# A change to a kernel

A Trainium2 kernel in raw Bass for eight cores. Each change is traced through the code before it is run; then its result is given, and at the end why.

## The inputs

From the reference program:

~~~python
kernel_name = 'mk_adaln_d1_jaxref_1024_5c5384'
~~~

The reference program's inputs, by name, type and shape, before any split over the cores:

~~~text
L0_attn_x: float32 [8, 4096, 1024]
L0_attn_W_qkv: float32 [1024, 3072]
L0_attn_b_qkv: float32 [3072]
L0_attn_ln_w: float32 [1024]
L0_attn_ln_b: float32 [1024]
L0_ffn_router_w: float32 [1024, 4]
L0_ffn_router_b: float32 [4]
L0_ffn_load_balancer: float32 [4]
L0_ffn_sw_w1: float32 [1024, 4096]
L0_ffn_sw_w3: float32 [1024, 4096]
L0_ffn_sw_w2: float32 [4096, 1024]
L0_ffn_me_eq_w: float32 [1024, 1024]
L0_ffn_me_eq_b: float32 [1024]
L0_ffn_me_wv: float32 [1024, 1024]
L0_ffn_me_bv: float32 [1024]
L0_ffn_me_wo: float32 [1024, 1024]
L0_ffn_me_bo: float32 [1024]
L0_ffn_me_c1w: float32 [1024, 2048]
L0_ffn_me_c1b: float32 [2048]
L0_ffn_me_c2w: float32 [2048, 1024]
L0_ffn_me_c2b: float32 [1024]
L0_ffn_ce_syn_w: float32 [1024, 1024]
L0_ffn_ce_syn_b: float32 [1024]
L0_ffn_ce_wv: float32 [1024, 1024]
L0_ffn_ce_bv: float32 [1024]
L0_ffn_ce_wo: float32 [1024, 1024]
L0_ffn_ce_bo: float32 [1024]
L0_ffn_ce_n1g: float32 [1024]
L0_ffn_ce_n1b: float32 [1024]
L0_ffn_ce_f1w: float32 [1024, 2048]
L0_ffn_ce_f1b: float32 [2048]
L0_ffn_ce_f2w: float32 [2048, 1024]
L0_ffn_ce_f2b: float32 [1024]
L0_ffn_ce_n2g: float32 [1024]
L0_ffn_ce_n2b: float32 [1024]
L0_ffn_ce_gen_w: float32 [1024, 1024]
L0_ffn_ce_gen_b: float32 [1024]
L0_ffn_ml_w1: float32 [1024, 4096]
L0_ffn_ml_b1: float32 [4096]
L0_ffn_ml_w2: float32 [4096, 1024]
L0_ffn_ml_b2: float32 [1024]
L0_c: float32 [8, 1024]
L0_wmod: float32 [1024, 6144]
~~~

## The kernel

This version passes the check below. Parts that the changes do not touch are left out, as marked.

~~~python
import contextlib
import itertools
import numpy as np
import ml_dtypes
import concourse.bass as bass
import concourse.mybir as mybir
from concourse.bass_utils import run_bass_kernel_spmd
F32 = mybir.dt.float32
BF16 = mybir.dt.bfloat16
AF = mybir.ActivationFunctionType
ALU = mybir.AluOpType
B, T, D = 8, 4096, 1024
NQ = 4
TQ = T // NQ
FC = D // 128
EPS = 1e-5
SCALE = 1.0 / 512.0
RINV = 1.0 / 1024.0
# ... lines 19 to 22 left out
V_BQ, V_BK, V_BV = 16, 17, 18
# ... lines 24 to 26 left out
DC_CAPL, DC_CBPL, DC_GA, DC_GB, DC_GW, DC_GB2 = 0, 8, 16, 24, 32, 40
NSLOT = 8
SLOT = 2048
STEPS = 48
class Counts:
    def __init__(self):
        self.now = {}
        self.value = {}
        self.counting = True
    def sig(self, sem, key=None, by=1):
        self.now[sem] = self.now.get(sem, 0) + by
        if key is not None:
            self.value[sem, key] = self.now[sem]
        return by
    def at(self, sem, key):
        return self.value.get((sem, key), 1) if self.counting else self.value[sem, key]
    def rewind(self):
        self.now = {}
        self.counting = False
class Nothing:
    def _same(self, *a, **k):
        return self
    wait_ge = then_inc = matmul = transpose = activation = dma_start = _same
# ... lines 50 to 56 stand in the diff
def build_nc():
    nc = bass.Bass("TRN2", target_bir_lowering=False)
    din = {}
    def dt_in(name, shape, dtype=F32):
        din[name] = nc.dram_tensor(name, shape, dtype, kind="ExternalInput").ap()
        return din[name]
    x_in = dt_in("x_fm", [D, T])
    c_in = dt_in("c_fm", [128, FC])
    for nm, n in SLOTS.items():
        dt_in(nm, [n, 128, SLOT])
    for nm in WHOLE:
        dt_in(nm, [128, 8192])
    router_in = dt_in("router", [128, 32])
    rb_in = dt_in("rb", [1, 4])
    lb_in = dt_in("lb", [1, 4])
    vecs_in = dt_in("vecs_fm", [128, 27, 8])
    bvrow_in = dt_in("bvrow", [1, D])
    ones_in = dt_in("ones_bf", [128, 128], BF16)
    ident_in = dt_in("ident", [128, 128])
    mask_in = dt_in("mask", [128, 384])
    hot_in = dt_in("hot", [4, 512], BF16)
    fused_sc = {nm: nc.dram_tensor(nm + "_sc", [n, 128, SLOT], BF16, kind="Internal").ap()
                for nm, n in FUSED.items()}
    x1_sc = nc.dram_tensor("x1_sc", [8, 128, 4096], F32, kind="Internal").ap()
    h2_sc = nc.dram_tensor("h2_sc", [8, 128, 4096], BF16, kind="Internal").ap()
# ... lines 82 to 85 left out
    with es:
# ... lines 87 to 103 left out
        vecs = sbt("vecs_s", [128, 27, 8])
        modc = sbt("modc", [128, 48])
        dcols = sbt("dcols", [128, 48])
        gsign = sbt("gsign", [128, 4, 8])
        ones = sbt("ones_s", [128, 128], BF16)
        sums = sbt("sums", [128, 128], BF16)
        ident = sbt("ident_s", [128, 128])
        identb = sbt("identb", [128, 128], BF16)
        mask = sbt("mask_s", [128, 384])
        hot = sbt("hot_s", [4, 512], BF16)
        w4 = sbt("w4", [4, 1024], BF16)
        routw = sbt("routw", [128, 8, 4], BF16)
# ... lines 116 to 122 left out
        epsc = sbt("epsc", [128, 1])
        cfm = sbt("cfm", [128, FC])
        silc = sbt("silc", [128, FC], BF16)
        bhl = sbt("bhl", [128, 8, 8, 2], BF16)
        bcol = sbt("bcol", [128, 8, 8])
        wkb = sbt("wkb", [128, 8], BF16)
# ... lines 129 to 135 stand in the diff
        S = {n: es.enter_context(nc.semaphore(n)) for n in names}
        C = Counts()
        acc = accs[:, :].rearrange("p (fc t) -> p fc t", t=1024)
        hbuf = hbufs[:, :].rearrange("p (fc t) -> p fc t", t=1024)
        u = us[:, :].rearrange("p (k t) -> p k t", t=1024)
        xh = xzs[:, :].rearrange("p (fc t) -> p fc t", t=512)
        z = xzs[:, :].bitcast(BF16).rearrange("p (fc t) -> p fc t", t=1024)
        acc16 = accs[:, :].bitcast(BF16)
        rrow, rrbf = wq[0:1, 0:8], stmp[0:1, 0, 0:8]
        bvrow, bvrbf = gtmp[0:1, :, :], grow[0:1, 0, :]
# ... lines 146 to 149 left out
        kT, synL, mwo = matrix(acc16[:, 0:8192]), matrix(acc16[:, 8192:16384]), matrix(acc16[:, 8192:16384])
        cwv, e1t = matrix(us[:, 0:8192]), matrix(us[:, 0:8192])
        f1t, e2t = matrix(us[:, 8192:16384]), matrix(us[:, 8192:16384])
        mwv = matrix(hbufs[:, :])
        whole = {"kT": kT, "cwv": cwv, "synL": synL, "mwv": mwv, "mwo": mwo}
        image = {"m0": images(hbufs[:, :], 4), "m2": images(acc16[:, 0:8192], 4),
                 "m1": images(acc16[:, 0:16384], 8)}
        ckc, b2c, t1c, t1m, t2m, bqk = [bcol[:, i, :] for i in range(6)]
        c0c = bcol[:, 6, 0:1]
        BHL = {"bk": 0, "bq": 1, "bqk": 2, "bs": 3, "t1c": 4, "be": 5, "t1m": 6, "t2m": 7}
        def half(n):
            return slice(n * 512, (n + 1) * 512)
        loads, ringpos = [], {}
        bank_of = {}
# ... lines 164 to 184 left out
        def tensor(t):
            turn = {"F": 0, "A": 0}
            frees = {}
            def claim(i, key):
                bank_of[key] = i
# ... lines 190 to 192 left out
                return P[i]
            def take(kind, key, evac):
                i = turn[kind] % 4 if kind == "F" else 4 + turn[kind] % 2
                turn[kind] += 1
                p = claim(i, key)
                frees[i] = (evac, key)
                return p
            def weights(key, n):
                if C.counting:
                    ringpos[key] = sum(1 for k in loads if k[1] not in WHOLE)
                    loads.append(key)
                t.wait_ge(wsem(key), wcount(key))
# ... lines 205 to 213 stand in the diff
                    m = t.matmul(p[:, cols], lhs(k), rhs(k), start=k == 0, stop=k == n - 1)
                m.then_inc(S["mm"], C.sig("mm", key))
            def stat(key, fc, mean_rhs, sq_rhs, bm, bq):
                if fc == 0:
                    claim(bm, key + ("mean",))
                    claim(bq, key + ("meansq",))
                t.matmul(P[bm][:], sums[:], mean_rhs, start=fc == 0, stop=fc == 7)
                t.matmul(P[bq][:], sums[:], sq_rhs, start=fc == 0, stop=fc == 7).then_inc(
                    S["mm"], C.sig("mm", key + ("stat", fc)))
            def attention(hh):
                held = {}
                for s in range(STEPS):
# ... lines 226 to 233 left out
                    if 13 <= s <= 16:
# ... lines 235 to 255 left out
                        if s == 16:
                            key = (hh, "keyb")
                            t.wait_ge(S["dve"], C.at("dve", "wkb16"))
# ... lines 259 to 306 left out
            def modulation(first, last):
                for mc in range(first, last):
                    if mc % 2 == 0:
                        w = weights((0, "wmod", mc // 2), 256)
                    key = ("mod", mc)
                    off = (mc % 2) * 128
                    group(take("F", key, "dve"), lambda k: w[:, k, off:off + 128],
# ... lines 314 to 330 stand in the diff
                            for c in range(4):
                                mt = t.matmul(p[:, c * 128:(c + 1) * 128],
# ... lines 333 to 346 stand in the diff
            def column(key, tiles, src, nout):
                t.wait_ge(S["dve"], C.at("dve", ("hl", src)))
                p = take("F", key, "dve")
                for m in range(nout):
                    lw = tiles(m)
                    for k in range(8):
                        mt = t.matmul(p[:, 2 * m:2 * m + 2], lw[k], bhl[:, BHL[src], k, :],
                                      start=k == 0, stop=k == 7)
# ... lines 355 to 404 stand in the diff
                if q + 1 < NQ:
                    work = itertools.chain(attention(2 * q + 2), attention(2 * q + 3))
                def router(k):
                    if k == 1:
                        key = (q, "logits")
                        p = take("F", key, "dve")
                        t.wait_ge(S["routw"], 16)
                        for t8 in range(8):
                            for kc in range(8):
                                m = t.matmul(p[:, t8 * 4:(t8 + 1) * 4],
                                             hbuf[:, kc, t8 * 128:(t8 + 1) * 128], routw[:, kc, :],
                                             start=kc == 0, stop=kc == 7)
                        m.then_inc(S["mm"], C.sig("mm", key))
                    if k == 12:
                        t.wait_ge(S["dve"], C.at("dve", (q, "wq", 3)))
                        for n in range(2):
                            key = (q, "w4", n)
                            p = take("F", key, "dve")
                            for i in range(4):
                                t8 = 4 * n + i
                                m = t.transpose(p[0:4, i * 128:(i + 1) * 128],
                                                wq[:, t8 * 4:(t8 + 1) * 4], ident[:])
                            m.then_inc(S["mm"], C.sig("mm", key))
                    if 14 <= k <= 21:
                        e, n = (k - 14) // 2, k % 2
                        key = (q, "grow", e, n)
                        p = take("F", key, "act")
                        t.wait_ge(S["dve"], C.at("dve", (q, "w4", n)))
                        t.matmul(p[:], hot[:, e * 128:(e + 1) * 128], w4[:, half(n)], start=True,
                                 stop=True).then_inc(S["mm"], C.sig("mm", key))
                def e0_hidden(part):
                    for c in range(16):
                        if c % 2 == 0:
                            i = part * 8 + c // 2
# ... lines 439 to 444 stand in the diff
                                      lambda k: hbuf[:, k, half(n)], key)
                            if c % 2 == 1 and n == 1:
                                release((q, "w1", i))
                                release((q, "w3", i))
                            if part == 0:
                                router(2 * c + n)
                            next(work, None)
                def out_stage(nm, part, last_hidden):
                    for fc in range(8):
                        w = weights((q, nm, part * 8 + fc), 128)
                        for n in range(2):
                            key = (q, nm, part, fc, n)
                            p = take("F", key, "dve")
                            for k in range(16):
                                if fc == 0 and k in (0, 8, 14, 15):
                                    sem, hid = last_hidden
                                    c = {0: 7, 8: 13, 14: 14, 15: 15}[k]
                                    t.wait_ge(S[sem], C.at(sem, (q, hid, part, c, n)))
# ... lines 463 to 468 left out
                def project(nm, nchunks, rhs, evac, first, between):
                    for c in range(nchunks):
# ... lines 471 to 473 left out
                        for n in range(2):
                            key = (q, nm, first // 8, c, n)
                            group(take("F", key, evac), lambda k: w[:, k, off:off + 128],
                                  lambda k: rhs[:, k, half(n)], key)
# ... lines 478 to 480 left out
                def norm_stat(nm, fc):
                    for n in range(2):
                        sem = "act" if nm == "n2" else "dve"
                        t.wait_ge(S[sem], C.at(sem, (q, nm, "sq", fc, n)))
                        bm, bq = (6, 7) if n == 0 else (4, 5)
                        stat((q, nm, n), fc, z[:, fc, half(n)], sq[:, (2 * fc + n) % 4, :], bm, bq)
# ... lines 487 to 493 stand in the diff
                for left in work:
                    pass
                def stats_behind(nm):
                    def between(c):
                        if c:
# ... lines 499 to 507 left out
                project("m2", 8, hbuf, "act", 0, stats_behind("n1"))
                project("m1", 16, hbuf, "act", 0, last_stat("n1"))
# ... lines 510 to 535 left out
        def scalar(s):
            def sig(key):
                return C.sig("act", key)
# ... lines 539 to 545 left out
            def attention(hh):
                for st in range(STEPS):
                    if st <= 3:
                        s.wait_ge(S[f"xload{st}"], 16 * (hh + 1))
# ... lines 550 to 554 left out
                    if st == 5:
                        s.wait_ge(S["mm"], C.at("mm", (hh, "ln1", "stat", 7)))
                        s.activation(var[:, 0, :], P[6][:], AF.Square).then_inc(
# ... lines 558 to 560 left out
                    if 9 <= st <= 12:
                        if st == 9 and hh:
                            s.wait_ge(S["h2st"], 16 * hh)
                        for fc in (2 * st - 18, 2 * st - 17):
                            s.wait_ge(S["dve"], C.at("dve", (hh, "ln1", "mul", fc)))
                            s.activation(hA[:, fc, :], xb[:, fc % 4, :], AF.Identity,
                                         bias=modc[:, fc:fc + 1],
                                         scale=dcols[:, DC_CAPL + fc:DC_CAPL + fc + 1]).then_inc(
                                S["act"], sig((hh, "h1", fc)))
                    if 13 <= st <= 16:
                        if st == 13 and hh == 0:
                            s.wait_ge(S["dve"], C.at("dve", ("ck", 1)))
                        for i in (2 * st - 26, 2 * st - 25):
                            s.wait_ge(S["mm"], C.at("mm", (hh, "k", i)))
                            for first, cnt, slot in segments(hh):
                                s.activation(kring[:, slot:slot + cnt, i, :],
# ... lines 577 to 579 left out
                                             AF.Identity, bias=ckc[:, i:i + 1]).then_inc(
                                    S["act"], sig((hh, "k", i)))
                    if 20 <= st <= 23:
                        for dc in (2 * st - 40, 2 * st - 39):
                            s.wait_ge(S["mm"], C.at("mm", (hh, "o", dc)))
                            s.activation(hA[:, dc, :], P[bank_of[hh, "o", dc]][:], AF.Copy).then_inc(
                                S["act"], sig((hh, "o", dc)))
                    if st == 26:
                        s.wait_ge(S["mm"], C.at("mm", (hh, "lna", "stat", 7)))
                        s.activation(var[:, 0, :], P[6][:], AF.Square).then_inc(
                            S["act"], sig((hh, "lna", "msq")))
                        s.activation(meanb[:, 0, :], P[6][:], AF.Copy).then_inc(
# ... lines 592 to 603 left out
                    if st == 39:
                        s.wait_ge(S["mm"], C.at("mm", (hh, "ln2", "stat", 7)))
                        s.activation(var[:, 0, :], P[6][:], AF.Square).then_inc(
                            S["act"], sig((hh, "ln2", "msq")))
                    if st == 41:
                        rstd_of((hh, "ln2"), 0)
                    if 43 <= st <= 46:
                        for fc in (2 * st - 86, 2 * st - 85):
                            s.wait_ge(S["dve"], C.at("dve", (hh, "ln2", "mul", fc)))
                            s.activation(hA[:, fc, :], xb[:, fc % 4, :], AF.Identity,
                                         bias=modc[:, 24 + fc:25 + fc],
# ... lines 615 to 622 stand in the diff
                        p = P[bank_of[key]][:]
                        if image_of is None:
                            out = image[nm][:, 2 * j:2 * j + 2, m, :]
                            p = p.rearrange("p (i n) -> p i n", n=256)
# ... lines 627 to 658 stand in the diff
                S["act"], sig(("gate", 1)))
            def ffn(q):
                work = iter(())
                if q + 1 < NQ:
                    work = itertools.chain(attention(2 * q + 2), attention(2 * q + 3))
                def router(k):
# ... lines 665 to 668 left out
                    if 14 <= k <= 21:
# ... lines 670 to 674 left out
                        s.activation(grow[:, e, half(n)], P[bank_of[key]][:], AF.Copy).then_inc(
                            S["act"], sig(key))
                def evac(key, out, func, bias):
                    s.wait_ge(S["mm"], C.at("mm", key))
                    s.activation(out, P[bank_of[key]][:], func, bias=bias).then_inc(
# ... lines 680 to 690 left out
                for part in range(2):
                    for c in range(16):
                        for n in range(2):
# ... lines 694 to 699 left out
                            s.activation(stmp[:, i % 4, :], P[bank_of[key]][:], AF.Silu).then_inc(
# ... lines 701 to 708 left out
                if q + 1 < NQ:
                    s.wait_ge(S["x1st"], 16 * (2 * q + 4))
# ... lines 711 to 738 left out
        def vector(v):
            def done(key):
                v.wait_ge(S["dve"], C.at("dve", key))
            def sig(key):
                return C.sig("dve", key)
            def attention(hh):
# ... lines 745 to 756 left out
                def variance(nm, after):
                    v.wait_ge(S["act"], C.at("act", (hh, nm, after)))
                    v.tensor_tensor(var[:, 0, :], P[7][:], var[:, 0, :], ALU.subtract).then_inc(
                        S["dve"], sig((hh, nm, "var")))
                for s in range(STEPS):
# ... lines 762 to 774 left out
                    if 13 <= s <= 16:
                        for i in (2 * s - 26, 2 * s - 25):
                            dv, tt = i // 4, i % 4
                            v.wait_ge(S["mm"], C.at("mm", (hh, "v", i)))
                            v.tensor_add(vring[:, ring6(hh, tt), half(dv)],
                                         P[bank_of[hh, "v", i]][:], bvrows[:, half(dv)]).then_inc(
                                S["dve"], sig((hh, "v", i)))
                    if s == 16:
                        v.wait_ge(S["mm"], C.at("mm", (hh, "keyb")))
                        for first, cnt, slot in segments(hh):
                            v.tensor_scalar(keyb[:, slot:slot + cnt],
                                            P[bank_of[hh, "keyb"]][:, first:first + cnt], c0c, None,
                                            ALU.add).then_inc(S["dve"], sig((hh, "keyb")))
                    if 17 <= s <= 19:
                        done((hh, "keyb"))
                        for j in (2 * s - 34, 2 * s - 33):
# ... lines 791 to 796 left out
                            v.scalar_tensor_tensor(sT[:, S_AT[j]:S_AT[j] + n],
                                                   P[bank_of[hh, "s", j]][:, 0:n],
                                                   keyb[:, slot:slot + 1], mask[:, o:o + n],
                                                   ALU.add, ALU.mult).then_inc(
# ... lines 801 to 810 left out
                    if 29 <= s <= 36:
# ... lines 812 to 820 left out
                        v.scalar_tensor_tensor(tmp, tmp, dcols[:, DC_GW + fc:DC_GW + fc + 1],
                                               rstd[:, 0, :], ALU.mult, ALU.mult).then_inc(
                            S["dve"], sig((hh, "x1 mul", fc)))
                        done((hh, "x1 mul", fc))
                        v.scalar_tensor_tensor(xh[:, fc, :], tmp,
                                               dcols[:, DC_GB2 + fc:DC_GB2 + fc + 1], xh[:, fc, :],
                                               ALU.add, ALU.add).then_inc(
# ... lines 828 to 833 left out
            def high_low(nm, src):
                hl = bhl[:, BHL[nm]]
                v.tensor_copy(hl[:, :, 0], src).then_inc(S["dve"], sig(("high", nm)))
                done(("high", nm))
                v.tensor_tensor(hl[:, :, 1], src, hl[:, :, 0], ALU.subtract).then_inc(
                    S["dve"], sig(("hl", nm)))
            def column(key, out, first, nout):
                v.wait_ge(S["mm"], C.at("mm", key))
                ps = P[bank_of[key]]
                if first is None:
                    v.tensor_copy(out, ps[:, 0:2 * nout:2]).then_inc(S["dve"], sig((key, "high")))
                else:
                    v.tensor_tensor(out, ps[:, 0:2 * nout:2], first, ALU.add).then_inc(
                        S["dve"], sig((key, "high")))
                done((key, "high"))
                v.tensor_tensor(out, ps[:, 1:2 * nout:2], out, ALU.add).then_inc(S["dve"], sig(key))
            def modulation(first, last):
                for mc in range(first, last):
                    v.wait_ge(S["mm"], C.at("mm", ("mod", mc)))
                    v.tensor_copy(modc[:, mc:mc + 1], P[bank_of["mod", mc]][:, 0:1]).then_inc(
                        S["dve"], sig(("mod", mc)))
                done(("mod", last - 1))
            def gate_column(gi, src0, dst):
                sgn, mag = gsign[:, 2 * gi, :], gsign[:, 2 * gi + 1, :]
                v.tensor_single_scalar(sgn, modc[:, src0:src0 + 8], 0.0, ALU.is_ge).then_inc(
                    S["dve"], sig(("ge", gi)))
                done(("ge", gi))
                v.tensor_scalar(sgn, sgn, 2.0, 1.0, ALU.mult, ALU.subtract).then_inc(
                    S["dve"], sig(("sgn", gi)))
                v.wait_ge(S["act"], C.at("act", ("gate", gi)))
                v.tensor_scalar_max(mag, mag, 0.25).then_inc(S["dve"], sig(("mag", gi)))
# ... lines 865 to 909 stand in the diff
                         vecs[:, V_LNW, :]).then_inc(S["dve"], sig("gw"))
# ... lines 911 to 944 stand in the diff
            gate_column(1, 40, DC_GB)
            def ffn(q):
                work = iter(())
                if q + 1 < NQ:
                    work = itertools.chain(attention(2 * q + 2), attention(2 * q + 3))
                waiting = []
                turn = {"gate": 0}
                def add_waiting():
                    key, g, fc, n = waiting.pop()
                    done(key)
                    v.scalar_tensor_tensor(acc[:, fc, half(n)], gtmp[:, g, :],
                                           dcols[:, DC_GB + fc:DC_GB + fc + 1], acc[:, fc, half(n)],
                                           ALU.mult, ALU.add).then_inc(
# ... lines 958 to 960 left out
                def gate(key, e, bias):
# ... lines 962 to 964 left out
                    if turn["gate"] == 0:
                        v.wait_ge(S["x1load"], 32 * (q + 1))
# ... lines 967 to 970 left out
                    if bias is None:
                        v.tensor_mul(gtmp[:, g, :], P[bank_of[key]][:], grow[:, e, half(n)]).then_inc(
                            S["dve"], sig(key))
                    else:
                        v.scalar_tensor_tensor(gtmp[:, g, :], P[bank_of[key]][:],
                                               vecs[:, bias, fc:fc + 1], grow[:, e, half(n)],
                                               ALU.add, ALU.mult).then_inc(S["dve"], sig(key))
# ... lines 978 to 980 left out
                    waiting.append((key, g, fc, n))
# ... lines 982 to 998 left out
                def router(k):
                    if k == 2:
                        v.wait_ge(S["mm"], C.at("mm", (q, "logits")))
                        for e in range(4):
                            v.tensor_scalar(lw(e), P[bank_of[q, "logits"]][:, e:32:4],
                                            rbl[:, e:e + 1], None, ALU.add).then_inc(
# ... lines 1005 to 1039 left out
                    if k == 13:
                        for n in range(2):
                            v.wait_ge(S["mm"], C.at("mm", (q, "w4", n)))
                            v.tensor_copy(w4[:, half(n)], P[bank_of[q, "w4", n]][0:4, :]).then_inc(
                                S["dve"], sig((q, "w4", n)))
                def norm(nm, c, g, b):
# ... lines 1046 to 1059 left out
                    if 4 <= c <= 11:
# ... lines 1061 to 1066 left out
                        for n in range(2):
                            done((q, nm, "mul", fc, n))
                            v.tensor_scalar(z[:, fc, half(n)], xb[:, (2 * fc + n) % 4, :],
                                            vecs[:, g, fc:fc + 1], vecs[:, b, fc:fc + 1],
                                            ALU.mult, ALU.add).then_inc(
                                S["dve"], sig((q, nm, "out", fc, n)))
                for part in range(2):
                    for c in range(16):
                        for n in range(2):
                            i = 2 * c + n
                            v.wait_ge(S["act"], C.at("act", (q, "u1", part, c, n)))
                            v.wait_ge(S["mm"], C.at("mm", (q, "u3", part, c, n)))
                            key = (q, "u", part, c, n)
                            v.tensor_mul(u[:, c, half(n)], stmp[:, i % 4, :],
                                         P[bank_of[q, "u3", part, c, n]][:]).then_inc(
# ... lines 1082 to 1089 left out
                for fc in range(8):
                    for n in range(2):
                        v.wait_ge(S["act"], C.at("act", (q, "m2", 0, fc, n)))
                        if fc >= 2:
                            v.wait_ge(S["mm"], C.at("mm", (q, "n1", n, "stat", fc - 2)))
                        v.tensor_mul(sq[:, (2 * fc + n) % 4, :], z[:, fc, half(n)],
                                     z[:, fc, half(n)]).then_inc(
# ... lines 1097 to 1100 left out
                for fc in range(8):
                    for n in range(2):
                        key = (q, "f2", 0, fc, n)
                        v.wait_ge(S["mm"], C.at("mm", key))
                        v.scalar_tensor_tensor(z[:, fc, half(n)], P[bank_of[key]][:],
                                               vecs[:, V_F2B, fc:fc + 1], z[:, fc, half(n)],
                                               ALU.add, ALU.add).then_inc(S["dve"], sig(key))
# ... lines 1108 to 1117 left out
        def gpsimd(g):
            g.dma_start(out=routw[:, :, :].rearrange("p k e -> p (k e)"), in_=router_in[:]).then_inc(
                S["routw"], 16)
            for key in loads:
                q, nm, j = key
                if nm in WHOLE:
                    if nm == "mwv":
                        g.wait_ge(S["m0st"], 16)
                    if nm == "mwo":
                        g.wait_ge(S["mm"], C.at("mm", ("m2", 1, 7)))
# ... lines 1128 to 1133 left out
                if nm in FUSED:
                    g.wait_ge(S[nm + "st"], 16)
                src = fused_sc[nm] if nm in FUSED else din[nm]
                o = (i % NSLOT) * SLOT
                g.dma_start(out=wring[:, o:o + SLOT], in_=src[j]).then_inc(
                    S[f"wslot{i % NSLOT}"], 16)
        def sync(y):
# ... lines 1141 to 1145 left out
            def attended(hh):
                y.wait_ge(S["dve"], C.at("dve", (hh, "x1", 7)))
                y.dma_start(out=x1_sc[hh], in_=xzs[:, :]).then_inc(S["x1st"], 16)
                if hh == 1 or hh % 2 == 0:
                    y.wait_ge(S["x1st"], 16 * (hh + 1))
                    for i in range(4):
                        y.wait_ge(S["dve"], C.at("dve", (hh, "ln2", "sub", 2 * i + 1)))
                        load_x(hh + 1, i)
# ... lines 1154 to 1180 stand in the diff
                if q + 1 < NQ:
                    attended(2 * q + 2)
                    attended(2 * q + 3)
                if q + 2 < NQ:
                    y.wait_ge(S["mm"], C.at("mm", (q, "gen", 0, 7, 1)))
                    for i in range(4):
# ... lines 1187 to 1193 stand in the diff
                                in_=acc[:, fc, :]).then_inc(S["ystore"], 16)
                y.wait_ge(S["ystore"], 128 * (q + 1))
                if q + 1 < NQ:
                    load_x1(q + 1)
        for program in (tensor, scalar, vector, gpsimd, sync):
            program(Nothing())
# ... lines 1200 to 1208 left out
def _columns(w, kc, n):
    w = np.asarray(w)
    r, c = w.shape
    b = w.reshape(r // (kc * 128), kc, 128, c // n, n).transpose(3, 0, 2, 1, 4)
    return np.ascontiguousarray(b).reshape(-1, 128, kc * n)
# ... lines 1214 to 1217 left out
def _host_inputs(inputs):
# ... lines 1219 to 1231 left out
    vecs = np.stack([np.asarray(r, dtype=np.float32) for r in vec_rows])
    vecs_fm = np.ascontiguousarray(vecs.reshape(27, 8, 128).transpose(2, 0, 1))
    p = np.arange(128)[:, None]
    i = np.arange(128)[None, :]
    mask = np.concatenate([i >= p, np.ones((128, 128), bool), i < p], axis=1)
    hot = np.zeros((4, 512), dtype=ml_dtypes.bfloat16)
    for e in range(4):
        hot[e, e * 128:(e + 1) * 128] = 1
    def whole(w):
        return _columns(w, 8, 1024)[0]
    shared = dict(
# ... lines 1243 to 1249 stand in the diff
        w1=_columns(f["sw_w1"], 8, 256), w3=_columns(f["sw_w3"], 8, 256), w2=_outputs(f["sw_w2"]),
        c2=_outputs(f["me_c2w"]), f1=_columns(f["ce_f1w"], 8, 256), f2=_outputs(f["ce_f2w"]),
        gen=_columns(f["ce_gen_w"], 8, 256), ml1=_columns(f["ml_w1"], 8, 256),
        ml2=_outputs(f["ml_w2"]), router=_columns(f["router_w"], 8, 4)[0],
        rb=f["router_b"].reshape(1, 4), lb=f["load_balancer"].reshape(1, 4),
        vecs_fm=vecs_fm, bvrow=np.ascontiguousarray(bqkv[2048:3072]).reshape(1, 1024),
        ones_bf=np.ones((128, 128), dtype=ml_dtypes.bfloat16),
        ident=np.eye(128, dtype=np.float32),
        mask=np.ascontiguousarray(mask.astype(np.float32) * np.float32(SCALE)), hot=hot,
    )
    in_maps = []
    for b in range(B):
        m = dict(shared)
        m["x_fm"] = np.ascontiguousarray(np.asarray(x[b]).T)
        m["c_fm"] = np.ascontiguousarray(np.asarray(c[b]).reshape(8, 128).T)
        in_maps.append(m)
# ... lines 1266 to 1274 left out
~~~

## The check

Each version is built for the chip and then run in the instruction-level simulator with its race detector on. The run must end, and the outputs must be finite and agree with the reference within bounds. A version can fail by a data race, a semaphore race, a deadlock, NaN or inf, wrong values, a read of memory that it has not written, or a refusal by the build. The simulator fills memory that was never written with NaN and refuses most reads of bytes that still belong to an earlier tile. The race detector takes semaphore waits and drains, with what follows from them, as order. Queue order serves between TensorE's matmuls and transposes, except in the row-tile case below; on another engine it does not order a compute instruction's write after an earlier compute instruction's read, whatever the distance. It also counts as data races, when nothing orders them, two engines on one PSUM bank and 32-partition quadrant, reads included; two matmuls from different row tiles of one tiling mode into one bank and quadrant; and two Pool instructions in which different Q7 cores both read or both write the same 16 partitions, the cores being counted from each operand's start partition. A wait on an engine's compute instruction covers its earlier compute instructions. Most reads of SBUF or PSUM bytes last written under another tensor's name are refused, padding included.

## Change 1, to the kernel above

~~~diff
--- before.py
+++ after.py
@@ -50,7 +50,7 @@
     tensor_copy = tensor_tensor = tensor_mul = tensor_add = tensor_scalar = _same
     tensor_scalar_add = tensor_scalar_max = tensor_single_scalar = _same
     scalar_tensor_tensor = reciprocal = memset = _same
-SLOTS = {"wmod": 24, "qT": 4, "synT": 4, "cwo": 4, "eqT": 4, "c1": 8, "wv": 4, "w1": 16, "w3": 16,
+SLOTS = {"wmod": 24, "qT": 4, "cwo": 4, "eqT": 4, "c1": 8, "wv": 4, "w1": 16, "w3": 16,
          "w2": 16, "c2": 8, "f1": 8, "f2": 8, "gen": 4, "ml1": 16, "ml2": 16}
 FUSED = {"m0": 4, "m1": 8, "m2": 4}
 WHOLE = ("kT", "cwv", "synL", "mwv", "mwo")
@@ -129,7 +129,7 @@
         b1c = sbt("b1c", [128, 16])
         keyb = sbt("keyb", [128, 6])
         P = [es.enter_context(nc.psum_tensor(f"p{i}", [128, 512], F32)) for i in range(8)]
-        names = ["mm", "act", "dve", "const", "ystore", "x1load", "h2load", "x1st", "h2st", "routw"]
+        names = ["mm", "act", "dve", "const", "ystore", "x1load", "h2load0", "h2load1", "x1st", "h2st", "routw"]
         names += [f"xload{i}" for i in range(4)]
         names += [nm + "st" for nm in FUSED] + [nm + "ld" for nm in WHOLE]
         names += [f"wslot{i}" for i in range(NSLOT)]
@@ -205,9 +205,11 @@
                 return wview(key, n)
             def release(key):
                 C.value["mm", ("slot", ringpos[key])] = C.now["mm"]
+            def ahead(nm):
+                if C.counting and (0, nm, 0) not in loads:
+                    loads.append((0, nm, 0))
             def whole_weight(nm):
-                if C.counting:
-                    loads.append((0, nm, 0))
+                ahead(nm)
                 t.wait_ge(S[nm + "ld"], 16)
             def group(p, lhs, rhs, key, n=8, cols=slice(0, 512)):
                 for k in range(n):
@@ -314,17 +316,17 @@
                           lambda k: silc[:, k:k + 1], key, cols=slice(0, 1))
                     if mc % 2 == 1:
                         release((0, "wmod", mc // 2))
-            def product(nm, lhs, rhs_of, nblocks, work, steps, extra=None):
-                for j in range(nblocks):
-                    if rhs_of is None:
-                        rhs = None
-                    else:
+            def product(nm, lhs, rhs_of, blocks, work, steps, extra=None):
+                count = 0
+                ringed = isinstance(rhs_of, str)
+                for j in blocks:
+                    if ringed:
                         rhs = [weights((0, rhs_of, 2 * j + kh), 512) for kh in range(2)]
                     for m in range(8):
                         key = (nm, j, m)
                         p = take("F", key, "act")
                         for k in range(8):
-                            r = e1t[:, k, half(j)] if rhs is None else rhs[k // 4][:, k % 4, :]
+                            r = rhs[k // 4][:, k % 4, :] if ringed else rhs_of[:, k, half(j)]
                             mt = t.matmul(p[:], lhs[:, k, m * 128:(m + 1) * 128], r, start=k == 0,
                                           stop=k == 7 and extra is None)
                         if extra is not None:
@@ -333,14 +335,15 @@
                                               extra[:, j * 4 + c, m * 128:(m + 1) * 128],
                                               identb[:], start=False, stop=c == 3)
                         mt.then_inc(S["mm"], C.sig("mm", key))
-                        if j * 8 + m < steps:
+                        if count < steps:
                             next(work)
-                    if rhs_of in COLUMN_OF:
+                            count += 1
+                    if ringed and rhs_of in COLUMN_OF:
                         nm_of, src = COLUMN_OF[rhs_of]
                         column((nm_of, j),
                                lambda m: [rhs[k // 4][:, k % 4, m * 128:(m + 1) * 128]
                                           for k in range(8)], src, 4)
-                    if rhs_of is not None:
+                    if ringed:
                         release((0, rhs_of, 2 * j))
                         release((0, rhs_of, 2 * j + 1))
             COLUMN_OF = {"qT": ("ck", "bk"), "cwo": ("b2", "t1c"), "c1": ("b1", "t2m")}
@@ -355,50 +358,62 @@
                 mt.then_inc(S["mm"], C.sig("mm", key))
             def of_whole(w):
                 return lambda m: [w[:, k, m * 128:(m + 1) * 128] for k in range(8)]
-            t.wait_ge(S["const"], C.at("const", "all"))
-            t.wait_ge(S["dve"], C.at("dve", "rows"))
-            p = take("F", "rb", "dve")
-            t.matmul(p[:, 0:4], ones[0:1, :], rrbf[:, 0:4], start=True, stop=False)
-            t.matmul(p[:, 0:4], ones[0:1, :], rrbf[:, 4:8], start=False, stop=True).then_inc(
-                S["mm"], C.sig("mm", "rb"))
-            for h in range(2):
-                t.matmul(take("F", ("bv", h), "dve")[:], ones[0:1, :], bvrbf[:, half(h)],
-                         start=True, stop=True).then_inc(S["mm"], C.sig("mm", ("bv", h)))
-            t.wait_ge(S["act"], C.at("act", "silc"))
-            modulation(0, 16)
+            def bias_rows():
+                t.wait_ge(S["dve"], C.at("dve", "rows"))
+                p = take("F", "rb", "dve")
+                t.matmul(p[:, 0:4], ones[0:1, :], rrbf[:, 0:4], start=True, stop=False)
+                t.matmul(p[:, 0:4], ones[0:1, :], rrbf[:, 4:8], start=False, stop=True).then_inc(
+                    S["mm"], C.sig("mm", "rb"))
+                for h in range(2):
+                    t.matmul(take("F", ("bv", h), "dve")[:], ones[0:1, :], bvrbf[:, half(h)],
+                             start=True, stop=True).then_inc(S["mm"], C.sig("mm", ("bv", h)))
+            def key_constant():
+                t.wait_ge(S["dve"], C.at("dve", ("hl", "bqk")))
+                p = take("F", "c0", "dve")
+                for k in range(8):
+                    for part in range(2):
+                        m = t.matmul(p[:, 0:1], ones[:], bhl[:, BHL["bqk"], k, part:part + 1],
+                                     start=k + part == 0, stop=k + part == 8)
+                m.then_inc(S["mm"], C.sig("mm", "c0"))
+            def run(work, steps):
+                for s in range(steps):
+                    next(work)
             a = attention(0)
             whole_weight("kT")
-            product("m0", kT, "qT", 2, a, 13)
+            product("m0", kT, "qT", range(2), a, 8)
+            t.wait_ge(S["act"], C.at("act", "silc"))
+            modulation(0, 8)
+            ahead("cwv")
+            modulation(8, 16)
+            ahead("synL")
+            run(a, 5)
             column("wkb", of_whole(kT), "bq", 8)
-            t.wait_ge(S["dve"], C.at("dve", ("hl", "bqk")))
-            p = take("F", "c0", "dve")
-            for k in range(8):
-                for part in range(2):
-                    m = t.matmul(p[:, 0:1], ones[:], bhl[:, BHL["bqk"], k, part:part + 1],
-                                 start=k + part == 0, stop=k + part == 8)
-            m.then_inc(S["mm"], C.sig("mm", "c0"))
+            key_constant()
+            bias_rows()
+            run(a, 4)
+            ahead("mwv")
             whole_weight("cwv")
-            product("f1t", cwv, "synT", 2, a, 0)
+            whole_weight("synL")
+            product("f1t", cwv, synL, range(1), a, 8)
+            modulation(16, 24)
+            product("f1t", cwv, synL, range(1, 2), a, 8)
             column("t1c", of_whole(cwv), "bs", 8)
-            modulation(16, 24)
-            for s in range(13, 17):
-                next(a)
-            whole_weight("synL")
             t.wait_ge(S["act"], C.at("act", ("f1t", 1, 7)))
-            product("m2", f1t, "cwo", 2, a, 16, synL)
+            product("m2", f1t, "cwo", range(1), a, 8, synL)
             modulation(24, 40)
+            ahead("mwo")
+            product("m2", f1t, "cwo", range(1, 2), a, 7, synL)
             whole_weight("mwv")
-            product("e1t", mwv, "eqT", 2, a, 15)
+            a = attention(1)
+            product("e1t", mwv, "eqT", range(2), a, 13)
             column("t1m", of_whole(mwv), "be", 8)
-            a = attention(1)
+            run(a, 4)
             whole_weight("mwo")
             t.wait_ge(S["act"], C.at("act", ("e1t", 1, 7)))
-            product("e2t", mwo, None, 2, a, 13)
+            product("e2t", mwo, e1t, range(2), a, 16)
             column("t2m", of_whole(mwo), "t1m", 8)
-            for s in range(13, 17):
-                next(a)
             t.wait_ge(S["act"], C.at("act", ("e2t", 1, 7)))
-            product("m1", e2t, "c1", 4, a, 31)
+            product("m1", e2t, "c1", range(4), a, 15)
             modulation(40, 48)
             def ffn(q):
                 work = iter(())
@@ -439,6 +454,8 @@
                             w1, w3 = weights((q, "w1", i), 256), weights((q, "w3", i), 256)
                         off = (c % 2) * 128
                         for n in range(2):
+                            if part == 0 and c == 0:
+                                t.wait_ge(S[f"h2load{n}"], 16 * (q + 1))
                             for nm, w, sem in (("u1", w1, "act"), ("u3", w3, "dve")):
                                 key = (q, nm, part, c, n)
                                 group(take("F", key, sem), lambda k: w[:, k, off:off + 128],
@@ -487,7 +504,6 @@
                         if fc == 7:
                             frees[bm] = ("act", (q, nm, n, "mb"))
                             frees[bq] = ("dve", (q, nm, n, "var"))
-                t.wait_ge(S["h2load"], 16 * 2 * (q + 1))
                 for part in range(2):
                     e0_hidden(part)
                     out_stage("w2", part, ("dve", "u"))
@@ -615,8 +631,9 @@
                                          scale=dcols[:, DC_CBPL + fc:DC_CBPL + fc + 1]).then_inc(
                                 S["act"], sig((hh, "h2", fc)))
                     yield
-            def product(nm, nblocks, work, steps, image_of=None):
-                for j in range(nblocks):
+            def product(nm, blocks, work, steps, image_of=None):
+                count = 0
+                for j in blocks:
                     for m in range(8):
                         key = (nm, j, m)
                         s.wait_ge(S["mm"], C.at("mm", key))
@@ -627,32 +644,41 @@
                         else:
                             out = image_of[:, m, half(j)]
                         s.activation(out, p, AF.Copy).then_inc(S["act"], sig(key))
-                        if j * 8 + m < steps:
+                        if count < steps:
                             next(work)
+                            count += 1
             def store_images(nm, n, flat):
                 s.wait_ge(S["act"], C.at("act", (nm, n // 2 - 1, 7)))
                 s.dma_start(out=fused_sc[nm].rearrange("i p n -> p i n"),
                             in_=flat.rearrange("p (i n) -> p i n", i=n)).then_inc(S[nm + "st"], 16)
+            def run(work, steps):
+                for st in range(steps):
+                    next(work)
+            for dst, src in ((vecs[:], vecs_in[:]), (cfm[:], c_in[:]), (ones[:], ones_in[:]),
+                             (ident[:], ident_in[:]), (mask[:], mask_in[:]), (hot[:], hot_in[:]),
+                             (rrow[:, 0:4], rb_in[:]), (rrow[:, 4:8], lb_in[:]),
+                             (bvrow, bvrow_in.rearrange("o (a b) -> o a b", a=2))):
+                s.dma_start(out=dst, in_=src).then_inc(S["const"], C.sig("const", "all", 16))
             s.wait_ge(S["const"], C.at("const", "all"))
             s.activation(silc[:], cfm[:], AF.Silu).then_inc(S["act"], sig("silc"))
             a = attention(0)
-            product("m0", 2, a, 13)
+            product("m0", range(2), a, 8)
             store_images("m0", 4, hbufs[:, :])
-            product("f1t", 2, a, 0, f1t)
+            run(a, 9)
+            product("f1t", range(1), a, 8, f1t)
             s.wait_ge(S["dve"], C.at("dve", ("mod", 23)))
             s.activation(gsign[:, 1, :], modc[:, 16:24], AF.Abs).then_inc(
                 S["act"], sig(("gate", 0)))
-            for st in range(13, 17):
-                next(a)
-            product("m2", 2, a, 16)
+            product("f1t", range(1, 2), a, 8, f1t)
+            product("m2", range(1), a, 8)
+            product("m2", range(1, 2), a, 7)
             store_images("m2", 4, acc16[:, 0:8192])
-            product("e1t", 2, a, 15, e1t)
             a = attention(1)
-            product("e2t", 2, a, 13, e2t)
-            for st in range(13, 17):
-                next(a)
+            product("e1t", range(2), a, 13, e1t)
+            run(a, 4)
+            product("e2t", range(2), a, 16, e2t)
             s.wait_ge(S["m2st"], 16)
-            product("m1", 4, a, 31)
+            product("m1", range(4), a, 15)
             store_images("m1", 8, acc16[:, 0:16384])
             s.wait_ge(S["dve"], C.at("dve", ("mod", 47)))
             s.activation(gsign[:, 3, :], modc[:, 40:48], AF.Abs).then_inc(
@@ -865,45 +891,46 @@
                 done(("mag", gi))
                 v.tensor_mul(dcols[:, dst:dst + 8], sgn, mag).then_inc(S["dve"], sig(("clip", gi)))
                 done(("clip", gi))
+            def run(work, steps):
+                for s in range(steps):
+                    next(work)
             v.memset(epsc[:], EPS).then_inc(S["dve"], sig("eps"))
             v.wait_ge(S["const"], C.at("const", "all"))
+            v.tensor_scalar(sums[:], ones[:], RINV, None, ALU.mult).then_inc(S["dve"], sig("sums"))
+            high_low("bk", vecs[:, V_BK, :])
+            high_low("bq", vecs[:, V_BQ, :])
+            a = attention(0)
+            run(a, 8)
+            for j in range(2):
+                column(("ck", j), ckc[:, 4 * j:4 * j + 4], None, 4)
+            v.tensor_mul(bqk, vecs[:, V_BQ, :], vecs[:, V_BK, :]).then_inc(S["dve"], sig("bqk"))
             v.tensor_copy(rrbf, rrow).then_inc(S["dve"], sig("rrbf"))
             v.tensor_copy(bvrbf.rearrange("o (a b) -> o a b", a=2), bvrow).then_inc(
                 S["dve"], sig("rows"))
-            v.tensor_scalar(sums[:], ones[:], RINV, None, ALU.mult).then_inc(S["dve"], sig("sums"))
             v.tensor_copy(identb[:], ident[:]).then_inc(S["dve"], sig("identb"))
-            v.tensor_mul(bqk, vecs[:, V_BQ, :], vecs[:, V_BK, :]).then_inc(S["dve"], sig("bqk"))
-            high_low("bk", vecs[:, V_BK, :])
-            high_low("bq", vecs[:, V_BQ, :])
             done("bqk")
             high_low("bqk", bqk)
             high_low("bs", vecs[:, V_SYNB, :])
             high_low("be", vecs[:, V_EQB, :])
+            modulation(0, 16)
+            v.tensor_scalar_add(dcols[:, DC_CAPL:DC_CAPL + 8], modc[:, 8:16], 1.0).then_inc(
+                S["dve"], sig("ca"))
+            done("ca")
+            run(a, 5)
+            column("wkb", bcol[:, 7, :], None, 8)
+            done("wkb")
+            v.tensor_copy(wkb[:], bcol[:, 7, :]).then_inc(S["dve"], sig("wkb16"))
+            v.wait_ge(S["mm"], C.at("mm", "c0"))
+            v.tensor_copy(c0c, P[bank_of["c0"]][:, 0:1]).then_inc(S["dve"], sig("c0"))
             v.wait_ge(S["mm"], C.at("mm", "rb"))
             v.tensor_copy(rbl[:], P[bank_of["rb"]][:, 0:4]).then_inc(S["dve"], sig("rb"))
             for h in range(2):
                 v.wait_ge(S["mm"], C.at("mm", ("bv", h)))
                 v.tensor_copy(bvrows[:, half(h)], P[bank_of["bv", h]][:]).then_inc(
                     S["dve"], sig(("bv", h)))
-            modulation(0, 16)
-            v.tensor_scalar_add(dcols[:, DC_CAPL:DC_CAPL + 8], modc[:, 8:16], 1.0).then_inc(
-                S["dve"], sig("ca"))
-            done("ca")
-            a = attention(0)
-            for s in range(8):
-                next(a)
-            column(("ck", 0), ckc[:, 0:4], None, 4)
-            for s in range(8, 13):
-                next(a)
-            column(("ck", 1), ckc[:, 4:8], None, 4)
-            column("wkb", bcol[:, 7, :], None, 8)
-            done("wkb")
-            v.tensor_copy(wkb[:], bcol[:, 7, :]).then_inc(S["dve"], sig("wkb16"))
-            v.wait_ge(S["mm"], C.at("mm", "c0"))
-            v.tensor_copy(c0c, P[bank_of["c0"]][:, 0:1]).then_inc(S["dve"], sig("c0"))
-            column("t1c", t1c, vecs[:, V_CEBV, :], 8)
-            done("t1c")
-            high_low("t1c", t1c)
+            done(("bv", 1))
+            run(a, 4)
+            run(a, 8)
             modulation(16, 24)
             gate_column(0, 16, DC_GA)
             v.tensor_mul(dcols[:, DC_GW:DC_GW + 8], dcols[:, DC_GA:DC_GA + 8],
@@ -911,34 +938,32 @@
             v.tensor_mul(dcols[:, DC_GB2:DC_GB2 + 8], dcols[:, DC_GA:DC_GA + 8],
                          vecs[:, V_LNB, :]).then_inc(S["dve"], sig("gates"))
             done("gates")
-            for s in range(13, 17):
-                next(a)
-            for j in range(2):
-                for s in range(8):
-                    next(a)
-                column(("b2", j), b2c[:, 4 * j:4 * j + 4], vecs[:, V_CEBO, 4 * j:4 * j + 4], 4)
-            done(("b2", 1))
-            v.tensor_tensor(b2c, b2c, vecs[:, V_SYNB, :], ALU.add).then_inc(S["dve"], sig("b2 all"))
+            run(a, 8)
+            column("t1c", t1c, vecs[:, V_CEBV, :], 8)
+            done("t1c")
+            high_low("t1c", t1c)
+            run(a, 8)
+            column(("b2", 0), b2c[:, 0:4], vecs[:, V_CEBO, 0:4], 4)
             modulation(24, 40)
             v.tensor_scalar_add(dcols[:, DC_CBPL:DC_CBPL + 8], modc[:, 32:40], 1.0).then_inc(
                 S["dve"], sig("cb"))
             done("cb")
-            for s in range(33, STEPS):
-                next(a)
+            run(a, 7)
+            column(("b2", 1), b2c[:, 4:8], vecs[:, V_CEBO, 4:8], 4)
+            done(("b2", 1))
+            v.tensor_tensor(b2c, b2c, vecs[:, V_SYNB, :], ALU.add).then_inc(S["dve"], sig("b2 all"))
+            a = attention(1)
+            run(a, 13)
             column("t1m", t1m, vecs[:, V_MEBV, :], 8)
             done("t1m")
             high_low("t1m", t1m)
-            a = attention(1)
-            for s in range(13):
-                next(a)
+            run(a, 4)
+            run(a, 16)
             column("t2m", t2m, vecs[:, V_MEBO, :], 8)
             done("t2m")
             high_low("t2m", t2m)
-            for s in range(13, 17):
-                next(a)
             for j in range(4):
-                for s in range(8 if j < 3 else 7):
-                    next(a)
+                run(a, (8, 7, 0, 0)[j])
                 column(("b1", j), b1c[:, 4 * j:4 * j + 4],
                        vecs[:, V_C1B0 + j // 2, 4 * (j % 2):4 * (j % 2) + 4], 4)
             modulation(40, 48)
@@ -1154,27 +1179,22 @@
                 y.wait_ge(S["act"], C.at("act", (hh, "h2", 7)))
                 y.dma_start(out=h2_sc[hh], in_=hA[:, :, :].rearrange("p k t -> p (k t)")).then_inc(
                     S["h2st"], 16)
-            def load_h2(q):
-                y.wait_ge(S["h2st"], 16 * (2 * q + 2))
-                for n in range(2):
-                    y.dma_start(out=hbuf[:, :, half(n)], in_=h2_sc[2 * q + n].rearrange(
-                        "p (k t) -> p k t", t=512)).then_inc(S["h2load"], 16)
+            def load_h2(q, n):
+                y.wait_ge(S["h2st"], 16 * (2 * q + n + 1))
+                y.dma_start(out=hbuf[:, :, half(n)], in_=h2_sc[2 * q + n].rearrange(
+                    "p (k t) -> p k t", t=512)).then_inc(S[f"h2load{n}"], 16)
             def load_x1(q):
                 y.wait_ge(S["x1st"], 16 * (2 * q + 2))
                 for n in range(2):
                     y.dma_start(out=acc[:, :, half(n)], in_=x1_sc[2 * q + n].rearrange(
                         "p (k t) -> p k t", t=512)).then_inc(S["x1load"], 16)
-            for dst, src in ((vecs[:], vecs_in[:]), (ones[:], ones_in[:]), (ident[:], ident_in[:]),
-                             (mask[:], mask_in[:]), (hot[:], hot_in[:]), (cfm[:], c_in[:]),
-                             (rrow[:, 0:4], rb_in[:]), (rrow[:, 4:8], lb_in[:]),
-                             (bvrow, bvrow_in.rearrange("o (a b) -> o a b", a=2))):
-                y.dma_start(out=dst, in_=src).then_inc(S["const"], C.sig("const", "all", 16))
             for i in range(4):
                 load_x(0, i)
             attended(0)
+            y.wait_ge(S["mm"], C.at("mm", "t1m"))
+            load_h2(0, 0)
             attended(1)
-            y.wait_ge(S["mm"], C.at("mm", "t1m"))
-            load_h2(0)
+            load_h2(0, 1)
             y.wait_ge(S["m1st"], 16)
             load_x1(0)
             for q in range(NQ):
@@ -1187,7 +1207,8 @@
                         load_x(2 * q + 4, i)
                 if q + 1 < NQ:
                     y.wait_ge(S["mm"], C.at("mm", (q, "ml1", 1, 15, 1)))
-                    load_h2(q + 1)
+                    for n in range(2):
+                        load_h2(q + 1, n)
                 for fc in range(8):
                     y.wait_ge(S["dve"], C.at("dve", (q, "y", fc)))
                     y.dma_start(out=y_out[fc * 128:(fc + 1) * 128, q * TQ:(q + 1) * TQ],
@@ -1243,7 +1264,7 @@
         wmod=_columns(inputs["L0_wmod"], 8, 256),
         qT=_columns(wqkv[:, 0:1024].T, 4, 512), kT=whole(wqkv[:, 1024:2048].T),
         wv=_columns(wqkv[:, 2048:3072], 4, 512),
-        cwv=whole(f["ce_wv"]), synT=_columns(f["ce_syn_w"].T, 4, 512),
+        cwv=whole(f["ce_wv"]),
         synL=whole(f["ce_syn_w"].T), cwo=_columns(f["ce_wo"], 4, 512),
         mwv=whole(f["me_wv"]), eqT=_columns(f["me_eq_w"].T, 4, 512), mwo=whole(f["me_wo"]),
         c1=_columns(f["me_c1w"], 4, 512),
~~~

### Trace

1. Hunks in order.
- `SLOTS`: `synT` dropped; host entry dropped too.
- `names`: `h2load` becomes `h2load0`, `h2load1`.
- Tensor helpers: new `ahead(nm)` appends `(0, nm, 0)` to `loads` once; `whole_weight` uses it.
- Tensor `product`: takes a block range, a string or an AP as `rhs_of`, and a `count` of steps.
- Tensor prologue: bias rows, key constant, modulation and attention steps reordered; `ahead` calls for `cwv`, `synL`, `mwv`, `mwo`.
- Tensor FFN: waits `h2load{n}` per half at part 0, c 0.
- Scalar: `product` by range; constant DMAs moved here from sync; prologue reordered.
- Vector: prologue reordered.
- Sync: `load_h2(q, n)` per half, the first one before `attended(1)`.

2. Attention step totals. Attention(0) on tensor: 8 + 5 + 4 + 8 + 8 + 8 + 7 = 48. Scalar: 8 + 9 + 8 + 8 + 8 + 7 = 48. Vector: 8 + 5 + 4 + 8 + 8 + 8 + 7 = 48. Attention(1) on tensor: 13 + 4 + 16 + 15 = 48; scalar the same; vector 13 + 4 + 16 + 8 + 7 = 48. All equal `STEPS = 48`, so no generator is left short or overrun.

3. Constants. Does tensor read a constant without a wait now that its `const` wait is gone? `bias_rows` reads `ones`, `rrbf` and `bvrbf` behind `t.wait_ge(S["dve"], C.at("dve", "rows"))`, and vector issued `rows` after `v.wait_ge(S["const"], ...)`. `key_constant` waits for `("hl", "bqk")`, issued after `rows` and `identb`. `modulation` waits for `silc`, which scalar issues after its own `const` wait. Nine DMAs of 16 give 144, and each waiter waits for the full total. This closes.

4. Bias rows. `bvrows` is read at attention step 13 by vector; `done(("bv", 1))` precedes `run(a, 4)`, which is steps 13 to 16. `keyb` uses `c0c`, copied before that as well. Tensor claims F banks in the order wkb, c0, rb, bv 0, bv 1, and vector evacuates them in that same order, so the four-bank rotation does not cross here. Closed.

5. `h2st` on the split load. Could the wait `16 * (2 * q + n + 1)` be met by a mixture of two stores? Scalar at st 9 does `s.wait_ge(S["h2st"], 16 * hh)`, so half hh's `h2` is produced only after store hh − 1 has landed, and sync's store hh waits for `(hh, "h2", 7)`. Stores on this semaphore are therefore serial. For q = 0, n = 0 the wait is 16, after store 0 alone. Each `h2load{n}` gets one DMA per q, waited at 16·(q+1). Closed.

6. Sync order at the start. `attended(0)`, then the wait on `t1m`, then `load_h2(0, 0)`, then `attended(1)`. Does `t1m` need anything from `attended(1)`? Tensor reaches `t1m` after 13 steps of attention(1), whose x loads are issued in `attended(0)` through `load_x(hh + 1, i)`. `attended(1)` is not needed for it. Nothing closes a cycle here. The `mwv` reads in `hbufs` precede `t1m` on TensorE, so the load cannot overtake them.

7. `loads` order. Gpsimd walks `for key in loads:` strictly in order, and `loads` is filled by the counting pass of `tensor` in the order of calls. Leaving out what attention adds, the appended order is: kT; qT 0 to 3; wmod 0 to 3; cwv; wmod 4 to 7; synL; (steps) mwv; wmod 8 to 11; cwo 0, 1; wmod 12 to 19; mwo; cwo 2, 3; eqT 0 to 3; c1; wmod 20 to 23.
- `mwv`: gpsimd does `g.wait_ge(S["m0st"], 16)`. The store follows scalar's m0 block 1, which needs only qT and kT, both earlier in the list. This closes.
- `cwv` and `synL` carry no printed extra wait, and their destinations `us[:, 0:8192]` and `acc16[:, 8192:16384]` have no printed earlier user.

8. `mwo`. The gpsimd lines are `if nm == "mwo":` then `g.wait_ge(S["mm"], C.at("mm", ("m2", 1, 7)))`. The diff leaves them as they are. In tensor, `ahead("mwo")` stands after `modulation(24, 40)` and before `product("m2", f1t, "cwo", range(1, 2), a, 7, synL)`. Question: does the event it waits for need a load that comes later in the list?

9. By hand, j = 1 of that product: `ringed` is true, so `rhs = [weights((0, rhs_of, 2 * j + kh), 512) for kh in range(2)]` asks for cwo 2 and cwo 3. In the counting pass, `weights` does `loads.append(key)` at that point, so both sit behind `(0, "mwo", 0)`. In the real pass tensor stops at `t.wait_ge(wsem(key), wcount(key))` for cwo 2. Gpsimd issues cwo 2 only after it has passed the mwo wait. The key `("m2", 1, 7)` is signalled by `mt.then_inc(S["mm"], C.sig("mm", key))` with j = 1, m = 7, that is, after all eight m blocks which read cwo 2 and 3.

10. Could something else satisfy either side? `C.at` gives the exact count recorded for `("m2", 1, 7)` in the second pass, so that `mm` count cannot be reached while TensorE is stuck ahead of its block 1. The slot semaphore of cwo 2 is raised only by gpsimd's DMA in the same loop. Lines 1128 to 1133 are left out, but they come after the wait on the same in-order engine and cannot undo it. Before the change, `mwo` entered `loads` through `whole_weight("mwo")` after the whole m2 product, when the wait was satisfiable. The cycle is closed: gpsimd waits for m2 block 1, and m2 block 1 waits for gpsimd.

11. Does something fail before that? The earlier reads of `kT`, `cwv` and `synL` each stand behind `t.wait_ge(S[nm + "ld"], 16)`. `product("f1t", cwv, synL, range(1), ...)` uses `rhs_of[:, k, half(j)]` on an AP, legal as the moving operand. Scalar writes m2 images into `acc16[:, 0:8192]` behind `mm` counts later than the last `kT` read in `column("wkb", ...)`. No earlier race appears in the printed lines.

12. Weighing: the cycle of steps 8 to 10 is met in the prologue on every schedule, before any output is stored. The other moved waits, constants and split loads close. The forecast is a hang: gpsimd on the `mm` count for `("m2", 1, 7)`, tensor on the ring slot of cwo 2, and the other engines behind them.

Verdict before the run: it deadlocks (chance of passing: 2 in 100).

### Result

The version deadlocked.

~~~text
DeadlockException: Deadlock detected!
simulate(): machine quiescent with 5 timeline(s) still parked — deadlock:
  Core 0: PE waits for PL, PL waits for PE.
  Core 0: PE is stuck at I-1435 (EventSemaphore, just before kernel.py:330): wslot2 (Sem125) is 64 and must be >= 80. PL I-33025 (DMACopy, kernel.py:1163) would add 16, but comes 3 instructions after I-33022, where PL is stuck; 69 more instructions would add to it.
  Core 0: PL is stuck at I-33022 (EventSemaphore, just before kernel.py:1153): mm (Sem100) is 142 and must be >= 150. PE I-1449 (Matmult, kernel.py:334) would add 1, but comes 14 instructions after I-1435, where PE is stuck; 2179 more instructions would add to it.
  Core 0: DVE is stuck at I-27515 (EventSemaphore, just before kernel.py:777): act (Sem101) is 98 and must be >= 101. ACT I-23851 (Activation, kernel.py:646) would add 1, but comes 1 instruction after I-23850, where ACT is stuck; 1564 more instructions would add to it.
  Core 0: SP is stuck at I-34217 (EventSemaphore, just before kernel.py:1167): dve (Sem102) is 153 and must be >= 155. DVE I-27516 (TensorTensor, kernel.py:777) would add 1, but comes 1 instruction after I-27515, where DVE is stuck; 2351 more instructions would add to it.
  Core 0: ACT is stuck at I-23850 (EventSemaphore, just before kernel.py:646): mm (Sem100) is 142 and must be >= 143. PE I-1449 (Matmult, kernel.py:334) would add 1, but comes 14 instructions after I-1435, where PE is stuck; 2179 more instructions would add to it.
~~~

## Trying a fix

Steps 8 to 10 found it: PL's wait for mm 150 (at 142) is the `mwo` wait for `("m2", 1, 7)`, and PE's wait for wslot2 80 (at 64) is cwo 2, listed behind it. `ahead("mwo")` must follow block 1 of m2.

~~~diff
--- before.py
+++ after.py
@@ -402,6 +402,6 @@
             product("m2", f1t, "cwo", range(1), a, 8, synL)
             modulation(24, 40)
+            product("m2", f1t, "cwo", range(1, 2), a, 7, synL)
             ahead("mwo")
-            product("m2", f1t, "cwo", range(1, 2), a, 7, synL)
             whole_weight("mwv")
             a = attention(1)
~~~

The list now holds cwo 2 and 3 before mwo, so block 1 can raise mm to 150 before gpsimd needs it, and synL is still overwritten only after its last read. The mwo load still precedes eqT. No count changes. The remaining risk lies past the old stop: the early `load_h2(0, 0)`, the reordered attention(1) steps and the left-out ring lines have not run yet. Chance of passing: 83 in 100.

The patched version passed the check.

The pass confirms the new list order and shows no second fault in the simulator; the patched version was not run on a chip. The patch cures the fault and gives up no possible overlap, since the `mwo` wait already held that load until m2 block 1 ended. One phrase of the forecast is false: that the left-out ring lines "have not run yet". Wslot2 stood at 64, so four ring loads had landed on that slot alone, and those lines had already run for them.

## Why change 1 failed

Each engine runs its program in order, so a wait in it must not depend on work listed behind it on the same engine. The rule follows from the code: gpsimd walks `loads` in one loop. Before the change, `whole_weight("mwo")` appended the key only after the whole m2 product, which kept the wait satisfiable. A chip would hang as well; the Trainium skill's page on debugging hangs lists an unsatisfiable set of semaphore waits as a cause.

The trace in hindsight. The forecast of the trace was right. Steps 8 to 10 decided it, and the message shows the same PE and PL pair.

At least two of its steps rest on more than the print. In step 4 the order "wkb, c0, rb, bv 0, bv 1" is right, but that "the four-bank rotation does not cross here" also rested on `claim`, some of whose lines are left out.

In step 7 "have no printed earlier user" is true as worded: `image` places `m2` and `m1` in `acc16`, but those come later. Omitted lines may use these buffers too, so the print alone does not prove the two destinations free.

The pass of the patched version settles the doubts about constants, split loads and step totals for the simulator.

To carry over. When a load is moved earlier in a queue that one engine issues in order, check that the event its own wait names needs nothing that the same engine issues behind that wait.
